# A change to a kernel

A Trainium2 kernel in raw Bass. Each change is traced through the code before it is run; then its result is given, and at the end why.

## The inputs

From the reference program:

~~~python
kernel_name = 'mk_decoder_postln_d2_seqx_r4_9e2a17'
~~~

The reference program's inputs, by name, type and shape:

~~~text
x: float32 [16, 128, 256]
ctx_512: float32 [16, 128, 128]
itok_BxS2xS_0_7: int32 [16, 128, 128]
L0_attn_w_attn: float32 [256, 768]
L0_attn_b_attn: float32 [768]
L0_attn_w_proj: float32 [256, 256]
L0_attn_b_proj: float32 [256]
L0_xattn_proj_in: float32 [8, 512, 256]
L0_xattn_proj_out: float32 [8, 256, 512]
L0_ffn_q_w: float32 [256, 256]
L0_ffn_k_w: float32 [256, 256]
L0_ffn_v_w: float32 [256, 256]
L0_ffn_out_w: float32 [256, 256]
L0_ffn_gate_w: float32 [256, 256]
L0_ffn_gate_b: float32 [256]
L0_ffn_scale_w: float32 [16, 16]
L0_ffn_n1_g: float32 [256]
L0_ffn_n1_b: float32 [256]
L0_ffn_n2_g: float32 [256]
L0_ffn_n2_b: float32 [256]
L0_ffn_moe_gate_w: float32 [256, 8]
L0_ffn_moe_gate_b: float32 [8]
L0_ffn_w1: float32 [8, 256, 512]
L0_ffn_b1: float32 [8, 512]
L0_ffn_ln_g: float32 [8, 512]
L0_ffn_ln_b: float32 [8, 512]
L0_ffn_w2: float32 [8, 512, 256]
L0_ffn_b2: float32 [8, 256]
L0_ffn_res_scale: float32 [8]
L1_attn_w_qkv: float32 [768, 256]
L1_attn_w_out: float32 [256, 256]
L1_attn_b_out: float32 [256]
L1_xattn_Wq: float32 [256, 256]
L1_xattn_bq: float32 [256]
L1_xattn_Wk: float32 [128, 256]
L1_xattn_bk: float32 [256]
L1_xattn_Wv: float32 [128, 256]
L1_xattn_bv: float32 [256]
L1_xattn_Wo: float32 [256, 256]
L1_xattn_bo: float32 [256]
L1_ffn_router_w: float32 [256, 8]
L1_ffn_w_gate: float32 [8, 256, 128]
L1_ffn_w_up: float32 [8, 256, 128]
L1_ffn_w_down: float32 [8, 128, 256]
L1_ffn_ws_gate: float32 [256, 256]
L1_ffn_ws_up: float32 [256, 256]
L1_ffn_ws_down: float32 [256, 256]
~~~

## The kernel

This version passes the check below. Parts that the changes do not touch are left out, as marked.

~~~python
from contextlib import ExitStack
import concourse.bass as bass
import concourse.mybir as mybir
import numpy as np
F32 = mybir.dt.float32
BF16 = mybir.dt.bfloat16
F32R = mybir.dt.float32r
I32 = mybir.dt.int32
U32 = mybir.dt.uint32
ALU = mybir.AluOpType
ACT = mybir.ActivationFunctionType
AX = mybir.AxisListType
P = 128
NB = 16
D = 256
KT = D // P
H = 16
DK = D // H
HP = 32
HG = P // HP
NG = H // HG
# ... lines 22 to 33 left out
CAUSAL, SCALED, ROTARY, CROSS = range(4)
# ... lines 35 to 40 left out
def wait(eng, sem, value):
    if isinstance(value, int) and value <= 0:
        return
    eng.wait_ge(sem, value)
def attention_steps(eng, stage, step):
    for b in range(3):
        step(at(stage, b), at(stage, b - 1) if b > 0 else None, at(stage, b - 2) if b > 1 else None)
    with eng.Fori(0, (NB - 4) // 2) as j:
        for u in range(2):
            step(*(At(stage, j * 2 + (3 + u - back), j + (3 + u - back) // 2, (3 + u - back) % 2) for back in range(3)))
    step(at(stage, NB - 1), at(stage, NB - 2), at(stage, NB - 3))
    step(None, at(stage, NB - 1), at(stage, NB - 2))
    step(None, None, at(stage, NB - 1))
def program(nc, t, out):
    ctx = ExitStack()
    with ctx:
        def sb(name, shape, dt=F32):
            return ctx.enter_context(nc.sbuf_tensor(name, shape, dt))
        def sem(name):
            return ctx.enter_context(nc.semaphore(name))
        def dram(name, shape, dt=F32):
            return nc.dram_tensor(name, shape, dt).ap()
        x1 = dram("x1_dram", [NB, P, D])
        x2 = dram("x2_dram", [NB, P, D])
        xr = dram("xr_dram", [NB, P, D])
        x3_rows = dram("x3_dram", [TOK, D])
        x3 = x3_rows.rearrange("(b p) d -> b p d", p=P)
        routed = dram("routed_dram", [SLOTS * P, ROW])
        x4 = dram("x4_dram", [NB, P, D])
        x5 = dram("x5_dram", [NB, P, D])
        X_IN = [t["x"], x2, x3, x4]
# ... lines 72 to 77 stand in the diff
        identb = sb("identb", [P, P], BF16)
        maskq = sb("maskq", [P, HG, P], BF16)
# ... lines 80 to 86 stand in the diff
        gatew = sb("gatew", [P, KT, D])
        bqkv = sb("bqkv", [P, 2, 3 * D])
        bout = sb("bout", [P, 4, D])
        scalew = sb("scalew", [P, D])
        gateb = sb("gateb", [P, D])
        n1g = sb("n1g", [P, D])
        n1b = sb("n1b", [P, D])
        w7r = sb("w7r", [P, KT, E])
        wlog = sb("wlog", [P, KT, E])
        blog = sb("blog", [P, E])
        n2g = sb("n2g", [P, D])
        n2b = sb("n2b", [P, D])
        ones = sb("ones", [P, P])
        lower = sb("lower", [P, P])
        ascend = sb("ascend", [P, E])
        descend = sb("descend", [P, E])
        iotas = sb("iotas", [P, E, NB])
        slotn = sb("slotn", [P, SLOTS, E])
        keepmask = sb("keepmask", [P, E, NB])
        loaded = sem("loaded_constants")
        init = sem("init")
        x_loaded = [sem(f"x_loaded_{i}") for i in range(2)]
        x_stored = [sem(f"x_stored_{i}") for i in range(2)]
        xT_made = sem("xT_made")
        qkv_made = sem("qkv_made")
        qkT_made = sem("qkT_made")
        s_made = sem("s_made")
        probsT_made = sem("probsT_made")
        av_made = sem("av_made")
        o_made = sem("o_made")
        attT_made = sem("attT_made")
# ... lines 118 to 128 stand in the diff
        rden_done = sem("rden_done")
        att_kept = sem("att_kept")
        res_done = sem("res_done")
        ln_step = sem("ln_step")
        ln_done = sem("ln_done")
        xb_done = sem("xb_done")
        rstd_done = sem("rstd_done")
        kdiag_cleared = sem("kdiag_cleared")
        passed = sem("passed")
        lin_step = sem("lin_step")
        tanh_done = sem("tanh_done")
        fac_done = sem("fac_done")
        gate_made = sem("gate_made")
        gz_done = sem("gz_done")
        gth_done = sem("gth_done")
        gated_done = sem("gated_done")
        gatedT_made = sem("gatedT_made")
        gatedT_kept = sem("gatedT_kept")
        n1_step = sem("n1_step")
        big_loaded = sem("big_loaded")
        e_loaded = [sem(f"e_loaded_{g}") for g in range(NGR)]
        e_ctx = sem("e_ctx")
        e_wloaded = sem("e_wloaded")
        e_stored = sem("e_stored")
        e_xT_made = sem("e_xT_made")
        e_gate_made = sem("e_gate_made")
# ... lines 155 to 226 left out
        start = ExitStack()
        maskf = start.enter_context(nc.sbuf_tensor("maskf", [P, P], F32))
        consts = [(ident, t["ident"]), (maskf, t["maskq"]), (cosb, t["cos"]), (sinb, t["sin"]), (wqkv, t["wqkv"]), (wo, t["wo"]), (gatew, t["gatew"]),
                  (wlog, t["wlog"]), (w7r, t["w7r"]), (ones, t["ones"]), (lower, t["lower"])]
        rows = [(bqkv[:, 0, :], t["b_qkv0"]), (bqkv[:, 1, :], t["b_qkv3"]), (bout[:, 0, :], t["b_o0"]),
                (bout[:, 2, :], t["b_o2"]), (bout[:, 3, :], t["b_o3"]), (scalew[:], t["scale_w"]),
                (gateb[:], t["gate_b"]), (n1g[:], t["n1_g"]), (n1b[:], t["n1_b"]),
                (n2g[:], t["n2_g"]), (n2b[:], t["n2_b"]), (blog[:], t["b_log"]), (descend[:], t["descend"]), (ascend[:], t["ascend"]),
                (iotas[:].rearrange("p e b -> p (e b)"), t["iotas"]), (slotn[:].rearrange("p s e -> p (s e)"), t["slotn"]),
                (keepmask[:].rearrange("p e b -> p (e b)"), t["keepmask"])]
        LOADED = 16 * (len(consts) + len(rows))
        with nc.Block() as block:
            @block.sync
            def _(sp):
                for dst, src in consts:
                    sp.dma_start(dst[:], src).then_inc(loaded, 16)
                for dst, src in rows:
                    sp.dma_start(dst, src.partition_broadcast(P)).then_inc(loaded, 16)
                sp.wait_ge(loaded, LOADED)
            @block.vector
            def _(dve):
                dve.wait_ge(loaded, LOADED)
                dve.tensor_copy(identb[:], ident[:])
                dve.tensor_copy(maskq[:], maskf[:].unsqueeze(1).broadcast_to([P, HG, P]))
            @block.gpsimd
# ... lines 252 to 264 stand in the diff
                                   (f_xres, 1), (f_xT_made, KT), (f_res, GB), (f_done, GB), (f_stored, 16), (f_xT_kept, 1), (f_wB_kept, 1),
                                   (f_silu, 1), (f_lo, 1), (f_hid, 3), (f_o_made, 2), (f_logit_made, 1), (f_wB_made, 1), (f_exp, 1)):
                    pool.sem_inc(s_, credit)
        start.close()
        def attention(stage, prefetch):
            scope = ExitStack()
            def sb(name, shape, dt=F32):
                return scope.enter_context(nc.sbuf_tensor(f"{name}_{stage}", shape, dt))
            x = [sb(f"x_{i}", [P, D]) for i in range(2)]
# ... lines 274 to 281 stand in the diff
            oT = sb("oT", [P, NG, P])
            rden = sb("rden", [P, H])
            att = sb("att", [P, D])
            attT = sb("attT", [P, KT, P])
            y = sb("y", [P, D])
            stats = sb("stats", [P, 6])
            mv = sb("mv", [P, 2])
            var = sb("var", [P, 1])
            rstd = sb("rstd", [P, 1])
            xo = [sb(f"xo_{i}", [P, D]) for i in range(2)]
            tmpa = sb("tmpa", [P, 2 * D])
            tmpb = sb("tmpb", [P, 2 * D])
            lin = sb("lin", [P, H])
            tanh_q = sb("tanh_q", [P, H])
            fac = sb("fac", [P, H])
            gz = sb("gz", [P, D])
            gth = sb("gth", [P, D])
            gated = sb("gated", [P, D])
            TL, TR = TB[:, 0:D], TB[:, D:2 * D]
            def attention_sp(sp, stage):
                src, dst = X_IN[stage], X_OUT[stage]
                def load(a):
                    wait(sp, xT_made, a.n - 1)
                    wait(sp, xb_done, a.n - 1)
                    sp.dma_start(x[a.p][:], src[bass.ds(a.b, 1)].rearrange("a p n -> (a p) n")).then_inc(x_loaded[a.p], 16)
                    if stage == CROSS:
# ... lines 308 to 312 left out
                    load(at(stage, b))
                with sp.Fori(0, (NB - 4) // 2) as j:
                    for u in range(2):
                        load(At(stage, j * 2 + (3 + u), j + 1 + u, 1 - u))
                        store(At(stage, j * 2 + u, j, u))
                load(at(stage, NB - 1))
                for b in range(NB - 4, NB):
                    store(at(stage, b))
                for i in range(2):
                    sp.wait_ge(x_stored[i], 16 * (NB // 2) * (stage + 1) + 16)
            def x_count(a, stage):
                return (a.half + 1) * (32 if stage == CROSS else 16) + 16 * (NB // 2) * stage
            def keep_kT(copy, r):
                rows = slice(HP * r, HP * (r + 1))
                return copy(kdiag[rows, :, r, :], QKB[rows, :].rearrange("p (g k) -> p g k", g=NG))
            def attention_pe(pe, stage):
                def transposes(dst, src_of, n, inc):
                    for k in range(n):
                        ins = pe.transpose(dst[:, k * P:(k + 1) * P], src_of(k), ident[:])
                    ins.then_inc(inc, 1)
                def step(a, c, l):
                    if l and stage == SCALED:
                        pe.wait_ge(attT_kept, l.n + 1)
                        wait(pe, res_done, l.n)
                        for k in range(KT):
                            ins = pe.matmul(TR, attT[:, k, :], gatew[:, k, :], start=k == 0, stop=k == KT - 1)
# ... lines 339 to 345 stand in the diff
                    if c:
                        probs_to_keys(c, 0)
                        probs_to_keys(c, 1)
                    if a:
                        pe.wait_ge(xT_kept, a.n + 1)
                        wait(pe, probs_kept, 4 * a.n - 1)
                        if stage == CROSS:
                            for k in range(KT):
                                pe.matmul(QKB[:, 0:D], xT[:, k, :], wqkv[:, stage, k, 0:D], start=k == 0, stop=k == KT - 1)
                            pe.matmul(QKB[:, D:2 * D], xT[:, KT, :], wqkv[:, stage, 0, D:2 * D], start=True, stop=True).then_inc(qkv_made, 1)
                            pe.matmul(VB[:, 0:D], xT[:, KT, :], wqkv[:, stage, 0, 2 * D:3 * D], start=True, stop=True).then_inc(qkv_made, 1)
                        else:
                            for k in range(KT):
                                ins = pe.matmul(QKB[:], xT[:, k, :], wqkv[:, stage, k, 0:2 * D], start=k == 0, stop=k == KT - 1)
                            ins.then_inc(qkv_made, 1)
                            for k in range(KT):
                                ins = pe.matmul(VB[:, 0:D], xT[:, k, :], wqkv[:, stage, k, 2 * D:3 * D], start=k == 0, stop=k == KT - 1)
                            ins.then_inc(qkv_made, 1)
                    if l and stage == SCALED:
                        pe.wait_ge(gated_done, l.b + 1)
                        transposes(TL, lambda k: gated[:, k * P:(k + 1) * P], KT, gatedT_made)
                    if c:
                        weighted_values(c, 0)
                        probs_to_keys(c, 2)
# ... lines 370 to 379 stand in the diff
                        if stage == SCALED:
                            pe.wait_ge(gatedT_kept, l.b + 1)
                        for k in range(KT):
                            ins = pe.matmul(TR, attT[:, k, :], wo[:, stage, k, :], start=k == 0, stop=k == KT - 1)
                        ins.then_inc(proj_made, 1)
                    if c:
                        weighted_values(c, 2)
                        weighted_values(c, 3)
                    if a:
                        scores(a, 0)
                        scores(a, 1)
                    if c:
                        pe.wait_ge(oT_kept, c.n + 1)
                        wait(pe, res_done, c.n)
                        transposes(TB, lambda k: oT[:, k, :], NG, o_made)
                    if a:
                        scores(a, 2)
                    if c:
                        pe.wait_ge(att_kept, c.n + 1)
                        transposes(TL, lambda k: att[:, k * P:(k + 1) * P], KT, attT_made)
                    if a:
# ... lines 401 to 407 stand in the diff
                        wait(pe, probs_kept, 4 * a.n + (0, -2, None, 1)[g])
# ... lines 409 to 415 stand in the diff
                    transposes(PTB[g % 2], lambda r: probs[g][:, r, :], HG, probsT_made)
                def weighted_values(c, g):
                    if g == 0:
                        wait(pe, oT_kept, c.n)
                        pe.wait_ge(v_kept, c.n + 1)
                    pe.wait_ge(probsT_kept, 4 * c.n + g + 1)
                    for r in range(HG):
                        ins = pe.matmul(OTB[HP * r:HP * (r + 1), g * P:(g + 1) * P], v[c.p][:, HG * g + r, :],
                                        probsT[g % 2][:, r, :], start=True, stop=True, skip_group_check=True)
                    ins.then_inc(av_made, 1)
                attention_steps(pe, stage, step)
            def attention_act(act, stage):
                def softmax_numerators(a, g):
                    act.wait_ge(max_kept, 4 * a.n + g + 1)
                    wait(act, probsT_made, 4 * a.n + g - 3)
                    for r in range(HG):
                        ins = act.activation(probs[g][:, r, :], SB[g][:, r * P:(r + 1) * P], ACT.Exp, bias=negmax[:, g, r:r + 1])
                    ins.then_inc(probs_kept, 1)
                def step(a, c, l):
                    if c:
                        softmax_numerators(c, 2)
                    if a:
                        act.wait_ge(xT_made, a.n + 1)
                        wait(act, qkv_made, 2 * a.n)
                        n = KT + 1 if stage == CROSS else KT
                        act.copy(xT[:, 0:n, :], VB[:, 0:n * P]).then_inc(xT_kept, 1)
                    if c:
                        softmax_numerators(c, 3)
                    if l and stage == SCALED:
                        act.wait_ge(gz_done, l.b + 1)
                        wait(act, gated_done, l.b)
                        act.activation(gth[:], gz[:], ACT.Tanh, scale=0.5).then_inc(gth_done, 1)
                        act.wait_ge(gatedT_made, l.b + 1)
                        act.mul(attT[:], TL, 0.5).then_inc(gatedT_kept, 1)
                    if a and stage == SCALED:
                        act.wait_ge(lin_step, 2 * a.b + 2)
# ... lines 452 to 463 stand in the diff
                        act.copy(oT[:], OTB[:]).then_inc(oT_kept, 1)
                    if a:
                        softmax_numerators(a, 0)
                        softmax_numerators(a, 1)
                    if c:
                        act.wait_ge(attT_made, c.n + 1)
                        wait(act, proj_made, c.n)
                        act.copy(attT[:], TL).then_inc(attT_kept, 1)
                act.wait_ge(kdiag_cleared, stage + 1)
                attention_steps(act, stage, step)
            def attention_dve(dve, stage):
                def step(a, c, l):
                    if l and stage == SCALED:
                        dve.wait_ge(gate_made, l.b + 1)
                        wait(dve, gth_done, l.b)
                        dve.tensor_tensor(gz[:], TR, gateb[:], ALU.add).then_inc(gz_done, 1)
                    if c:
                        keep_probs(c, 0)
                    if l and stage == SCALED:
                        dve.wait_ge(gth_done, l.b + 1)
                        wait(dve, gatedT_made, l.b)
                        dve.scalar_tensor_tensor(gated[:], gth[:], 1.0, att[:], ALU.add, ALU.mult).then_inc(gated_done, 1)
                    if c:
# ... lines 487 to 494 stand in the diff
                            dve.tensor_tensor(heads, made, bias, ALU.add).then_inc(qk_kept, 1)
                            keep_values(a)
                        if stage == SCALED:
# ... lines 498 to 509 stand in the diff
                            tb = tmpb[:].rearrange("p (h c d) -> p h c d", h=2 * H, c=2)
                            half = DK // 2
                            dve.tensor_tensor(tmpa[:].rearrange("p (h d) -> p h d", d=half), QKB[:].rearrange("p (h d) -> p h d", d=half),
                                              cosb[:].unsqueeze(1).broadcast_to([P, 4 * H, half]), ALU.mult).then_inc(rope_step, 1)
                            for i in range(2):
# ... lines 515 to 528 stand in the diff
                            keep_kT(dve.tensor_copy, r).then_inc(kT_kept[1], 1)
                    if l:
                        statistics(l)
                    if a:
                        row_max(a, 0)
                        row_max(a, 1)
                    if c:
                        dve.wait_ge(o_made, c.n + 1)
                        made = TB[:].rearrange("p (h d) -> p h d", h=H)
                        wait(dve, att_kept, c.n)
                        dve.reciprocal(rden[:], made[:, :, DK]).then_inc(rden_done, 1)
                        dve.wait_ge(rden_done, c.n + 1)
                        wait(dve, attT_made, c.n)
                        if stage == SCALED:
                            wait(dve, gated_done, c.b)
                        dve.tensor_tensor(att[:].rearrange("p (h d) -> p h d", h=H), made[:, :, 0:DK],
                                          rden[:].unsqueeze(2).broadcast_to([P, H, DK]), ALU.mult).then_inc(att_kept, 1)
                    if a:
                        row_max(a, 2)
                    if l:
                        normalise(l)
                    if a:
                        row_max(a, 3)
                def keep_values(a):
                    dve.wait_ge(qkv_made, 2 * a.n + 2)
                    wait(dve, av_made, 4 * a.n - 4)
                    made = VB[:, 0:D].rearrange("p (h d) -> p h d", h=H)
                    if stage == CAUSAL or stage == CROSS:
                        bias = bqkv[:, 0 if stage == CAUSAL else 1, 2 * D:3 * D].rearrange("p (h d) -> p h d", h=H)
                        dve.tensor_tensor(v[a.p][:, :, 0:DK], made, bias, ALU.add).then_inc(v_kept, 1)
                    else:
                        dve.tensor_copy(v[a.p][:, :, 0:DK], made).then_inc(v_kept, 1)
# ... lines 561 to 563 left out
                    dve.tensor_copy(probsT[g % 2][:].rearrange("p r q -> p (r q)"), PTB[g % 2][:]).then_inc(probsT_kept, 1)
                def row_max(a, g):
                    dve.wait_ge(s_made, 4 * a.n + g + 1)
                    dve.tensor_reduce(negmax[:, g, :], SB[g][:].rearrange("p (r k) -> p r k", r=HG),
                                      AX.X, ALU.max, negate=True).then_inc(max_kept, 1)
                def statistics(l):
                    dve.wait_ge(proj_made, l.n + 1)
                    dve.wait_ge(xb_done, l.n + 1)
                    wait(dve, ln_done, l.n)
                    dve.tensor_tensor(y[:], TR, xb[l.p][:], ALU.add).then_inc(res_done, 1)
                    dve.wait_ge(res_done, l.n + 1)
                    dve.bn_stats(stats[:], y[:]).then_inc(ln_step, 1)
                    dve.wait_ge(ln_step, 3 * l.n + 1)
                    dve.sem_inc(passed, 1)
                    dve.bn_aggr(mv[:], stats[:]).then_inc(ln_step, 1)
                    dve.wait_ge(ln_step, 3 * l.n + 2)
                    dve.tensor_scalar(var[:], mv[:, 1:2], EPS, None, ALU.add).then_inc(ln_step, 1)
                def normalise(l):
                    dve.wait_ge(rstd_done, l.n + 1)
                    stored = l.half * 16 + 16 * (NB // 2) * stage + 16
                    wait(dve, x_stored[l.p], stored)
                    if stage == SCALED:
                        dve.tensor_scalar(tmpb[:, 0:D], y[:], mv[:, 0:1], rstd[:], ALU.subtract, ALU.mult).then_inc(n1_step, 1)
                        dve.wait_ge(n1_step, 2 * l.b + 1)
                        dve.tensor_tensor(tmpb[:, D:2 * D], tmpb[:, 0:D], n1g[:], ALU.mult).then_inc(n1_step, 1)
                        dve.wait_ge(n1_step, 2 * l.b + 2)
# ... lines 590 to 596 stand in the diff
                def step(a, c, l):
                    if a:
                        pool.wait_ge(x_loaded[a.p], x_count(a, stage))
                        wait(pool, res_done, a.n - 1)
                        pool.tensor_tensor(xb[a.p][:], x[a.p][:], bout[:, stage, :], ALU.add).then_inc(xb_done, 1)
                    if l:
                        pool.wait_ge(ln_step, 3 * l.n + 3)
                        wait(pool, ln_done, l.n)
                        pool.tensor_tensor(rstd[:], var[:], minus_half[:, 0:1], ALU.pow).then_inc(rstd_done, 1)
                attention_steps(pool, stage, step)
            with nc.Block() as block:
                @block.sync
                def _(sp):
                    attention_sp(sp, stage)
                @block.tensor
                def _(pe):
                    attention_pe(pe, stage)
                @block.scalar
                def _(act):
                    for dst, src in prefetch:
                        act.dma_start(dst[:], src).then_inc(big_loaded, 16)
                    attention_act(act, stage)
                @block.vector
                def _(dve):
                    attention_dve(dve, stage)
                @block.gpsimd
# ... lines 623 to 628 left out
        def experts0():
            scope = ExitStack()
            def sb(name, shape, dt=F32):
                return scope.enter_context(nc.sbuf_tensor(name, shape, dt))
# ... lines 633 to 653 left out
            with nc.Block() as block:
# ... lines 655 to 675 left out
                def _(pool):
                    def split(e, i, last):
                        pool.wait_ge(e_o_made, last)
                        for k, (high, low) in enumerate(((wah, wal), (wbh, wbl))):
# ... lines 680 to 683 left out
                            pool.tensor_tensor(flat(low[i][:]), w_raw[:], flat(high[i][:].bitcast(F32)), ALU.subtract).then_inc(e_wlo, 1)
# ... lines 685 to 692 left out
                def _(pe):
                    def gates(m, i):
                        pe.wait_ge(e_masked, m + 1)
                        pe.wait_ge(e_gate_kept, m + 1)
                        pe.matmul(bank[6][:], ones[:], masked[i % 2][:], start=True, stop=True).then_inc(e_gate_made, 1)
                    def first(m, e, i):
# ... lines 699 to 702 left out
                        for c in range(HC):
                            z = bank[4 + c % 2]
# ... lines 705 to 711 left out
                    def second(m, i):
# ... lines 713 to 716 left out
                        for b in range(GB):
                            o = bank[2 * (i % 2) + b // 2][:, (b % 2) * D:(b % 2 + 1) * D]
# ... lines 719 to 724 left out
                    for g in range(NGR):
                        pe.wait_ge(e_loaded[g], 16)
                        for k in range(KT):
                            n = g * KT + k
                            wait(pe, e_xTl, n - 3)
                            for b in range(GB):
                                ins = pe.transpose(bank[n % 4][:, b * P:(b + 1) * P], acc[:, g * GB + b, k * P:(k + 1) * P], ident[:])
# ... lines 732 to 743 left out
                def _(act):
                    def keep_gates(m, i):
                        act.wait_ge(e_gate_made, m + (1 + GATE_C))
                        act.wait_ge(e_tmp, m * HC + (TMP_C - HC))
                        act.copy(gateB[i % 2][:], bank[6][:]).then_inc(e_gate_kept, 1)
                    for n in range(KT * NGR):
                        act.wait_ge(e_xT_made, n + 1)
                        act.copy(xTh[:, n % KT, cols(n // KT)], bank[n % 4][:]).then_inc(e_xTh, 1)
                    act.wait_ge(e_gate_made, 1 + GATE_C)
                    act.copy(gateB[0][:], bank[6][:]).then_inc(e_gate_kept, 1)
                    with act.Fori(0, E // 2) as j:
                        for i in range(STEP):
                            m = j * STEP + i
                            act.wait_ge(e_o_made, m + (O_C - 1))
                            for c in range(HC):
                                act.wait_ge(e_tmp, m * HC + (c + 1 + TMP_C))
                                act.copy(hidh[i % 2][:, c, :], hidden[c % 2][:]).then_inc(e_hi, 1)
                            keep_gates(m + 1, i + 1)
                @block.vector
                def _(dve):
# ... lines 764 to 768 left out
                    def gated(m, i, c):
                        dve.wait_ge(e_z_made, m * HC + (c + 1))
                        dve.wait_ge(e_lo, m * HC + (c - 1 + LO_C))
                        dve.scalar_tensor_tensor(hidden[c % 2][:], bank[4 + c % 2][:], 0.0, gateB[i % 2][:],
                                                 ALU.max, ALU.mult).then_inc(e_tmp, 1)
                    def low(m, i, c):
                        dve.wait_ge(e_hi, m * HC + (c + 1))
                        dve.tensor_tensor(hidl[i % 2][:, c, :], hidden[c % 2][:], hidh[i % 2][:, c, :].bitcast(F32), ALU.subtract).then_inc(e_lo, 1)
                    def add(m, i, h):
# ... lines 778 to 781 left out
                        dve.tensor_tensor(flat(acc[:, b:b + 2, :]), flat(acc[:, b:b + 2, :]), bank[2 * (i % 2) + h][:], ALU.add).then_inc(e_acc, 1)
                    for u in range(2):
                        dve.memset(number[u][:], float(u)).then_inc(e_number, 1)
                    for n in range(KT * NGR):
                        dve.wait_ge(e_xTh, n + 1)
                        dve.tensor_tensor(xTl[:, n % KT, cols(n // KT)], bank[n % 4][:], xTh[:, n % KT, cols(n // KT)].bitcast(F32),
                                          ALU.subtract).then_inc(e_xTl, 1)
# ... lines 789 to 828 left out
                    for b in range(NB):
                        dve.tensor_scalar(acc[:, b, :], acc[:, b, :], mvg[:, b, 0:1], rstdg[:, b:b + 1],
                                          ALU.subtract, ALU.mult).then_inc(e_done, 1)
            scope.close()
        def routing(posu, meta, se):
            scope = ExitStack()
            def sb(name, shape, dt=F32):
                return scope.enter_context(nc.sbuf_tensor(name, shape, dt))
# ... lines 837 to 840 left out
            with nc.Block() as block:
# ... lines 842 to 852 left out
                def _(pool):
# ... lines 854 to 857 left out
                    pool.dma_start(routed.rearrange("(s p) r -> p s r", p=P),
                                   fill[:].unsqueeze(1).broadcast_to([P, SLOTS, ROW])).then_inc(filled, 16)
# ... lines 860 to 864 left out
                def _(pe):
                    with pe.Fori(0, NGR // 2) as j:
                        for u in range(2):
                            pe.wait_ge(r_loaded[u], j * 16 + 16)
                            pe.wait_ge(r_xT_kept, j * 4 + (2 * u + 1))
                            for k in range(KT):
                                for b in range(GB):
                                    ins = pe.transpose(bank[2 * u + k][:, b * P:(b + 1) * P], xin[u][:, b, k * P:(k + 1) * P], ident[:])
# ... lines 873 to 875 left out
                            for b in range(GB):
                                for k in range(KT):
                                    ins = pe.matmul(bank[4 + u][:, b * E:(b + 1) * E], xinT[u][:, k, b * P:(b + 1) * P], wlog[:, k, :],
# ... lines 879 to 881 left out
                def _(act):
                    with act.Fori(0, NGR // 2) as j:
                        for u in range(2):
                            for k in range(KT):
                                act.wait_ge(r_xT_made, j * 4 + (2 * u + k + 1))
                                act.wait_ge(r_logit_made, j * 2 + (u + 1))
                                act.copy(xinT[u][:, k, :], bank[2 * u + k][:]).then_inc(r_xT_kept, 1)
                @block.vector
                def _(dve):
                    with dve.Fori(0, NGR // 2) as j:
                        for u in range(2):
                            dve.wait_ge(r_logit_made, j * 2 + (u + 3))
                            dve.tensor_tensor(lg[:, bass.ds((j * 2 + u) * GB, GB), :], bank[4 + u][:, 0:GB * E].rearrange("p (b e) -> p b e", b=GB),
                                              blog[:].unsqueeze(1).broadcast_to([P, GB, E]), ALU.add).then_inc(r_logit_kept, 1)
# ... lines 896 to 904 left out
            over = lambda a: a[:].unsqueeze(2).broadcast_to([P, NB, E])
            down = descend[:].unsqueeze(1).broadcast_to([P, NB, E])
            with nc.Block() as block:
                @block.vector
                def _(dve):
# ... lines 910 to 927 left out
                    link(dve.tensor_tensor(diff[:], v2[:], v1[:], ALU.subtract))
# ... lines 929 to 936 left out
                    link(dve.tensor_copy(flat(tot), bank[1][:, 0:E * NB]))
                    link(dve.tensor_tensor_scan(flat(upto), flat(keepmask), flat(tot), 0.0, ALU.mult, ALU.add))
                    link(dve.tensor_tensor(full[:], upto[:, :, NB - 1].unsqueeze(2).broadcast_to([P, E, NB]), iotas[:], ALU.is_gt))
                    link(dve.tensor_reduce(tiles[:], full[:], AX.X, ALU.add))
                    link(dve.tensor_tensor_scan(cum[:], ones[:, 0:E], tiles[:], 0.0, ALU.mult, ALU.add))
                    link(dve.tensor_tensor(base0[:], cum[:], tiles[:], ALU.subtract))
                    link(dve.tensor_scalar(base[:], base0[:], float(P), None, ALU.mult))
                    link(dve.tensor_tensor(flat(p1), bank[0][:, 0:E * NB], flat(upto), ALU.add))
                    link(dve.tensor_tensor(flat(p2), flat(p1), flat(tot), ALU.subtract))
                    link(dve.tensor_tensor(p3[:], p2[:], base[:].unsqueeze(2).broadcast_to([P, E, NB]), ALU.add))
# ... lines 947 to 949 left out
                    link(dve.tensor_tensor(started[:], slotn[:], cum[:].unsqueeze(1).broadcast_to([P, SLOTS, E]), ALU.is_ge))
                    link(dve.tensor_reduce(sef[:], started[:], AX.X, ALU.add))
                    link(dve.tensor_scalar(se[:], sef[:], float(E - 1), None, ALU.min))
# ... lines 953 to 957 left out
                def _(pe):
                    pe.wait_ge(r_step, R_ONEHOT)
                    pe.matmul(bank[0][:, 0:E * NB], lower[:], flat(onehot), start=True, stop=True).then_inc(r_rank, 1)
                    pe.matmul(bank[1][:, 0:E * NB], ones[:], flat(onehot), start=True, stop=True).then_inc(r_rank, 1)
            rowt = [sb(f"rowt_{i}", [P, ROW]) for i in range(2)]
            idx = [sb(f"idx_{i}", [P, 1], U32) for i in range(2)]
            with nc.Block() as block:
# ... lines 965 to 976 left out
                def _(dve):
                    def put(b, i):
                        dve.tensor_copy(rowt[i][:, 2 * D:ROW].unsqueeze(1), meta[:, bass.ds(b, 1), :]).then_inc(row_meta, 1)
# ... lines 980 to 999 left out
        def slots(se, wa, wb):
            scope = ExitStack()
            def sb(name, shape, dt=F32):
                return scope.enter_context(nc.sbuf_tensor(name, shape, dt))
# ... lines 1004 to 1019 left out
            HB, HTB, OB, XB = bank[0:2], bank[2:4], bank[4:6], bank[6]
# ... lines 1021 to 1030 left out
            with nc.Block() as block:
# ... lines 1032 to 1117 left out
                def _(act):
                    def step(x, a, c, d):
# ... lines 1120 to 1126 left out
                        if x:
# ... lines 1128 to 1130 left out
                            act.copy(xTt[:], XB[:, 0:D]).then_inc(t_xT_kept, 1)
                    steps(act, step)
                @block.vector
                def _(dve):
# ... lines 1135 to 1145 left out
                    def step(x, a, c, d):
# ... lines 1147 to 1152 left out
                        if d:
                            end = chain(t_end, d[0] * 6)
                            dve.wait_ge(t_rs2, d[0] + 1)
                            end(lambda: dve.tensor_scalar(nrm[:], res[:], mv2[:, 0:1], rs2[:], ALU.subtract, ALU.mult))
# ... lines 1157 to 1185 left out
                        if a:
# ... lines 1187 to 1189 left out
                            dve.tensor_scalar(hn[m % 2][:], hb[:], mvt[:, 0:1], rs1[:], ALU.subtract, ALU.mult).then_inc(t_hn, 1)
                        if c:
                            middle(lambda: dve.bn_stats(st2[:], res[:]))
                        if d:
# ... lines 1194 to 1196 left out
                            dve.tensor_scalar(z[m % 2][:], w3[:], mv3[:, 0:1], rs3[:], ALU.subtract, ALU.mult).then_inc(t_z, 1)
# ... lines 1198 to 1203 left out
        def experts1(w7g, w7u, w7d):
            scope = ExitStack()
            def sb(name, shape, dt=F32):
                return scope.enter_context(nc.sbuf_tensor("f_" + name, shape, dt))
# ... lines 1208 to 1228 left out
            over = lambda a: a[:].unsqueeze(2).broadcast_to([P, GB, E])
            up = ascend[:].unsqueeze(1).broadcast_to([P, GB, E])
            SHARED = UNITS - E
            GBANK, UBANK, WBANK, XBANK = bank[4], bank[5], bank[6], bank[7]
            with nc.Block() as block:
# ... lines 1234 to 1251 left out
                def _(pool):
                    for k in range(UNITS):
# ... lines 1254 to 1260 left out
                        for i, (raw, high, low) in enumerate(parts):
                            pool.wait_ge(f_whi, 3 * k + i + 1)
                            pool.tensor_tensor(low, raw, high.bitcast(F32), ALU.subtract).then_inc(f_wlo, 1)
# ... lines 1264 to 1272 left out
                def _(pe):
                    with pe.Fori(0, NGR) as g:
# ... lines 1275 to 1288 left out
                        def spread(k):
# ... lines 1290 to 1293 left out
                            for b in range(GB):
                                ins = pe.transpose(WBANK[:, b * P:(b + 1) * P], wts[:, b, e:e + 1].broadcast_to([P, P]), ident[:])
                            ins.then_inc(f_wB_made, 1)
                        def out_product(k):
# ... lines 1298 to 1301 left out
                            for b in range(GB):
                                o, w = bank[b][:, 0:D], slice(b * P, (b + 1) * P)
# ... lines 1304 to 1327 left out
                def _(act):
                    with act.Fori(0, NGR) as g:
                        for k in range(KT):
                            act.wait_ge(f_xT_made, g * KT + (k + 1 + KT))
                            act.wait_ge(f_o_made, g * UNITS + 2)
                            act.copy(xgT[:, k, :], XBANK[:]).then_inc(f_xT_kept, 1)
                        act.wait_ge(f_step, g * ROUTER + 3)
                        act.activation(es[:], sh[:], ACT.Exp).then_inc(f_exp, 1)
                        for k in range(UNITS):
# ... lines 1337 to 1339 left out
                            if k + 1 >= SHARED and k + 1 < UNITS:
                                act.wait_ge(f_wB_made, g * E + (k + 1 - SHARED + 2))
                                act.copy(wB[(k + 1) % 2][:], WBANK[:]).then_inc(f_wB_kept, 1)
                            act.wait_ge(f_hid, g * UNITS + (k + 4))
                            act.wait_ge(f_o_made, g * UNITS + (k + 1))
                            act.copy(hidh[k % 2][:], hid[k % 2][:]).then_inc(f_hi, 1)
                @block.vector
                def _(dve):
                    with dve.Fori(0, NGR) as g:
# ... lines 1349 to 1353 left out
                        def low(k):
                            dve.wait_ge(f_hi, g * UNITS + (k + 1))
                            dve.wait_ge(f_o_made, g * UNITS + (k + 1))
                            dve.tensor_tensor(hidl[k % 2][:], hid[k % 2][:], hidh[k % 2][:].bitcast(F32), ALU.subtract).then_inc(f_lo, 1)
                        for k in range(KT):
# ... lines 1359 to 1362 left out
                            dve.tensor_tensor(xTl[:, k, :], xgT[:, k, :], xTh[:, k, :].bitcast(F32), ALU.subtract).then_inc(f_split, 1)
# ... lines 1364 to 1366 left out
                        link(dve.tensor_tensor(sh[:], lg[:], over(mx), ALU.subtract))
# ... lines 1368 to 1403 left out
                        for b in range(GB):
                            dve.tensor_tensor(yg[:, b, :], bank[b][:, 0:D], xres[:, b, :], ALU.add).then_inc(f_res, 1)
# ... lines 1406 to 1417 left out
                        for b in range(GB):
                            dve.tensor_scalar(xog[:, b, :], yg[:, b, :], mvg[:, b, 0:1], rstdg[:, b:b + 1],
                                              ALU.subtract, ALU.mult).then_inc(f_done, 1)
            scope.close()
        attention(CAUSAL, [])
# ... lines 1423 to 1438 left out
def host_layout(inputs):
# ... lines 1440 to 1453 left out
    inv_freq = (1.0 / 10000.0 ** (np.arange(0, DK, 2, dtype=np.float32) / DK)).astype(np.float32)
# ... lines 1455 to 1463 left out
    par = np.concatenate([g["L0_ffn_ln_g"].reshape(E, HC, P).transpose(0, 2, 1), g["L0_ffn_ln_b"].reshape(E, HC, P).transpose(0, 2, 1),
                          np.broadcast_to(g["L0_ffn_res_scale"][:, None, None], (E, P, 1))], 2)
# ... lines 1466 to 1499 left out
~~~

## The check

Each version is built for the chip and then run in the instruction-level simulator with its race detector on. The run must end, and the outputs must be finite and agree with the reference within bounds. A version can fail by a data race, a semaphore race, a deadlock, NaN or inf, wrong values, a read of memory that it has not written, or a refusal by the build. The simulator fills memory that was never written with NaN and refuses most reads of bytes that still belong to an earlier tile.

## Change 1, to the kernel above

~~~diff
--- before.py
+++ after.py
@@ -72,6 +72,7 @@
         X_OUT = [x1, xr, x4, x5]
         bank = [ctx.enter_context(nc.psum_tensor(f"bank{i}", [P, 512], F32)) for i in range(8)]
         QKB, VB, OTB, TB = bank[0], bank[1], bank[2], bank[3]
+        QLB = bank[5]
         SB = [bank[4], bank[5], QKB, bank[4]]
         PTB = [bank[6], bank[7]]
         ident = sb("ident", [P, P])
@@ -80,7 +81,6 @@
         minus_half = sb("minus_half", [P, NB])
         cosb = sb("cosb", [P, DK // 2])
         sinb = sb("sinb", [P, 2, DK // 2])
-        qk = sb("qk", [P, 2, H, HP])
         v = [sb(f"v_{i}", [P, H, HP]) for i in range(2)]
         wqkv = sb("wqkv", [P, 4, KT, 3 * D])
         wo = sb("wo", [P, 4, KT, D])
@@ -118,11 +118,13 @@
         proj_made = sem("proj_made")
         xT_kept = sem("xT_kept")
         probs_kept = sem("probs_kept")
+        high_kept = sem("high_kept")
         qT_kept = sem("qT_kept")
         kT_kept = [sem(f"kT_kept_{i}") for i in range(2)]
         oT_kept = sem("oT_kept")
         attT_kept = sem("attT_kept")
         qk_kept = sem("qk_kept")
+        low_kept = sem("low_kept")
         v_kept = sem("v_kept")
         max_kept = sem("max_kept")
         probsT_kept = sem("probsT_kept")
@@ -252,13 +254,12 @@
             def _(pool):
                 pool.memset(minus_half[:], -0.5).then_inc(init, 1)
                 pool.memset(bout[:, 1, :], 0.0).then_inc(init, 1)
-                pool.memset(qk[:], 0.0).then_inc(init, 1)
                 for i in range(2):
                     pool.memset(v[i][:], 0.0).then_inc(init, 1)
-                pool.wait_ge(init, 5)
+                pool.wait_ge(init, 4)
                 for i in range(2):
                     pool.memset(v[i][:, :, DK:DK + 1], 1.0).then_inc(init, 1)
-                pool.wait_ge(init, 7)
+                pool.wait_ge(init, 6)
                 for s_, credit in ((x_stored[0], 16), (x_stored[1], 16), (t_y, 14), (e_o_made, 2), (e_gate_made, 2), (e_gate_kept, 1),
                                    (e_tmp, 2), (e_lo, 2), (e_acc, 8), (e_wlo, 2),
                                    (r_xT_kept, 1), (r_logit_kept, 1), (r_logit_made, 2),
@@ -274,8 +275,10 @@
             cx = [sb(f"cx_{i}", [P, P]) for i in range(2)]
             xb = [sb(f"xb_{i}", [P, D]) for i in range(2)]
             xT = sb("xT", [P, KT + 1, P])
-            qT = sb("qT", [P, NG, P])
-            kdiag = sb("kdiag", [P, NG, HG, P])
+            qk = sb("qk", [P, 2, H, DK])
+            kparts, qhigh, qlow = (sb(n, [P, H, 2, DK], F32R) for n in ("kparts", "qhigh", "qlow"))
+            qhT, qlT = (sb(n, [P, NG, P], F32R) for n in ("qhT", "qlT"))
+            kdiag = sb("kdiag", [P, NG, HG, P], F32R)
             negmax = sb("negmax", [P, NG, HG])
             probs = [sb(f"probs_{g}", [P, HG, P]) for g in range(NG)]
             probsT = [sb(f"probsT_{i}", [P, HG, P]) for i in range(2)]
@@ -339,7 +342,7 @@
                         ins.then_inc(gate_made, 1)
                     if a:
                         pe.wait_ge(x_loaded[a.p], x_count(a, stage))
-                        wait(pe, qT_kept, a.n)
+                        wait(pe, qT_kept, 2 * a.n)
                         if stage == CROSS:
                             pe.transpose(VB[:, KT * P:(KT + 1) * P], cx[a.p][:], ident[:])
                         transposes(VB, lambda k: x[a.p][:, k * P:(k + 1) * P], KT, xT_made)
@@ -370,10 +373,15 @@
                         weighted_values(c, 1)
                         probs_to_keys(c, 3)
                     if a:
-                        pe.wait_ge(qk_kept, a.n + 1)
-                        transposes(QKB, lambda g: qk[:, 1, HG * g:HG * (g + 1), :], NG, qkT_made)
+                        def heads(q):
+                            return lambda g: q[:, HG * g:HG * (g + 1)].bitcast(F32).rearrange("p h a d -> p (h a d)")
+                        pe.wait_ge(low_kept, 2 * a.n + 1)
+                        transposes(QKB, heads(kparts), NG, qkT_made)
                         pe.wait_ge(v_kept, a.n + 1)
-                        transposes(VB, lambda g: qk[:, 0, HG * g:HG * (g + 1), :], NG, qkT_made)
+                        pe.wait_ge(high_kept, 2 * a.n + 2)
+                        transposes(VB, heads(qhigh), NG, qkT_made)
+                        pe.wait_ge(low_kept, 2 * a.n + 2)
+                        transposes(QLB, heads(qlow), NG, qkT_made)
                     if l:
                         pe.wait_ge(attT_kept, l.n + 1)
                         wait(pe, res_done, l.n)
@@ -401,7 +409,7 @@
                         scores(a, 3)
                 def scores(a, g):
                     if g == 0:
-                        pe.wait_ge(qT_kept, a.n + 1)
+                        pe.wait_ge(qT_kept, 2 * a.n + 2)
                         for i in range(2):
                             pe.wait_ge(kT_kept[i], 2 * a.n + 2)
                     if g != 2:
@@ -409,7 +417,8 @@
                     s = SB[g]
                     if stage == CAUSAL:
                         pe.matmul(s[:], identb[:], maskq[:], start=True, stop=False)
-                    pe.matmul(s[:], qT[:, g, :], kdiag[:, g], start=stage != CAUSAL, stop=True).then_inc(s_made, 1)
+                    pe.matmul(s[:], qhT[:, g, :], kdiag[:, g], start=stage != CAUSAL, stop=False)
+                    pe.matmul(s[:], qlT[:, g, :], kdiag[:, g], start=False, stop=True).then_inc(s_made, 1)
                 def probs_to_keys(c, g):
                     pe.wait_ge(probs_kept, 4 * c.n + g + 1)
                     wait(pe, probsT_kept, 4 * c.n + g - 1)
@@ -452,12 +461,18 @@
                         wait(act, fac_done, a.b)
                         act.activation(tanh_q[:], lin[:], ACT.Tanh, scale=0.5).then_inc(tanh_done, 1)
                     if a:
-                        act.wait_ge(qkT_made, 2 * a.n + 1)
+                        act.wait_ge(qk_kept, a.n + 1)
+                        wait(act, qkT_made, 3 * a.n)
+                        act.copy(kparts[:, :, 0, :], qk[:, 1]).then_inc(high_kept, 1)
+                        act.copy(qhigh[:], qk[:, 0].unsqueeze(2).broadcast_to([P, H, 2, DK])).then_inc(high_kept, 1)
+                        act.wait_ge(qkT_made, 3 * a.n + 1)
                         wait(act, s_made, 4 * a.n)
                         for r in range(HG // 2):
                             keep_kT(act.copy, r).then_inc(kT_kept[0], 1)
-                        act.wait_ge(qkT_made, 2 * a.n + 2)
-                        act.mul(qT[:], VB[:], float(DK) ** -0.5).then_inc(qT_kept, 1)
+                        act.wait_ge(qkT_made, 3 * a.n + 2)
+                        act.mul(qhT[:], VB[:], float(DK) ** -0.5).then_inc(qT_kept, 1)
+                        act.wait_ge(qkT_made, 3 * a.n + 3)
+                        act.mul(qlT[:], QLB[:], float(DK) ** -0.5).then_inc(qT_kept, 1)
                     if c:
                         act.wait_ge(av_made, 4 * c.n + 4)
                         wait(act, o_made, c.n)
@@ -487,8 +502,8 @@
                         keep_probs(c, 1)
                     if a:
                         dve.wait_ge(qkv_made, 2 * a.n + 1)
-                        wait(dve, qkT_made, 2 * a.n)
-                        heads = qk[:, :, :, 0:DK]
+                        wait(dve, low_kept, 2 * a.n)
+                        heads = qk[:]
                         made = QKB[:].rearrange("p (a h d) -> p a h d", a=2, h=H)
                         if stage == CAUSAL or stage == CROSS:
                             bias = bqkv[:, 0 if stage == CAUSAL else 1, 0:2 * D].rearrange("p (a h d) -> p a h d", a=2, h=H)
@@ -498,12 +513,12 @@
                             dve.tensor_tensor(tmpa[:, 0:D], QKB[:, 0:D], scalew[:], ALU.mult).then_inc(lin_step, 1)
                             dve.wait_ge(lin_step, 2 * a.b + 1)
                             dve.tensor_reduce(lin[:], tmpa[:, 0:D].rearrange("p (h d) -> p h d", h=H), AX.X, ALU.add).then_inc(lin_step, 1)
-                            dve.tensor_copy(qk[:, 1, :, 0:DK], QKB[:, D:2 * D].rearrange("p (h d) -> p h d", h=H))
+                            dve.tensor_copy(qk[:, 1], QKB[:, D:2 * D].rearrange("p (h d) -> p h d", h=H))
                             keep_values(a)
                             dve.wait_ge(tanh_done, a.b + 1)
                             dve.tensor_scalar(fac[:], tanh_q[:], 1.0, None, ALU.add).then_inc(fac_done, 1)
                             dve.wait_ge(fac_done, a.b + 1)
-                            dve.tensor_tensor(qk[:, 0, :, 0:DK], QKB[:, 0:D].rearrange("p (h d) -> p h d", h=H),
+                            dve.tensor_tensor(qk[:, 0], QKB[:, 0:D].rearrange("p (h d) -> p h d", h=H),
                                               fac[:].unsqueeze(2).broadcast_to([P, H, DK]), ALU.mult).then_inc(qk_kept, 1)
                         if stage == ROTARY:
                             made4 = QKB[:].rearrange("p (h c d) -> p h c d", h=2 * H, c=2)
@@ -515,14 +530,21 @@
                                 dve.tensor_tensor(tb[:, :, i, :], made4[:, :, 1 - i, :],
                                                   sinb[:, i, :].unsqueeze(1).broadcast_to([P, 2 * H, half]), ALU.mult).then_inc(rope_step, 1)
                             dve.wait_ge(rope_step, 3 * a.b + 3)
-                            dve.tensor_tensor(qk[:].rearrange("p a h d -> p (a h) d")[:, :, 0:DK], tmpa[:].rearrange("p (h d) -> p h d", d=DK),
+                            dve.tensor_tensor(qk[:].rearrange("p a h d -> p (a h) d"), tmpa[:].rearrange("p (h d) -> p h d", d=DK),
                                               tmpb[:].rearrange("p (h d) -> p h d", d=DK), ALU.add).then_inc(qk_kept, 1)
                             keep_values(a)
+                    if a:
+                        dve.wait_ge(high_kept, 2 * a.n + 1)
+                        wait(dve, qkT_made, 3 * a.n)
+                        dve.tensor_tensor(kparts[:, :, 1, :], qk[:, 1], kparts[:, :, 0, :].bitcast(F32), ALU.subtract).then_inc(low_kept, 1)
+                        dve.wait_ge(high_kept, 2 * a.n + 2)
+                        dve.tensor_tensor(qlow[:], qk[:, 0].unsqueeze(2).broadcast_to([P, H, 2, DK]), qhigh[:].bitcast(F32),
+                                          ALU.subtract).then_inc(low_kept, 1)
                     if c:
                         keep_probs(c, 2)
                         keep_probs(c, 3)
                     if a:
-                        dve.wait_ge(qkT_made, 2 * a.n + 1)
+                        dve.wait_ge(qkT_made, 3 * a.n + 1)
                         wait(dve, s_made, 4 * a.n)
                         dve.sem_inc(passed, 1)
                         for r in range(HG // 2, HG):
@@ -590,7 +612,7 @@
                         dve.tensor_tensor(xo[l.p][:], tmpb[:, D:2 * D], n1b[:], ALU.add).then_inc(ln_done, 1)
                     else:
                         dve.tensor_scalar(xo[l.p][:], y[:], mv[:, 0:1], rstd[:], ALU.subtract, ALU.mult).then_inc(ln_done, 1)
-                dve.memset(kdiag[:].rearrange("p g r k -> p (g r k)"), 0.0).then_inc(kdiag_cleared, 1)
+                dve.memset(kdiag[:].bitcast(F32).rearrange("p g r k -> p (g r k)"), 0.0).then_inc(kdiag_cleared, 1)
                 dve.wait_ge(kdiag_cleared, stage + 1)
                 attention_steps(dve, stage, step)
             def attention_pool(pool, stage):
~~~

### Trace

1. Hunks in order.
   - `QLB = bank[5]` is a new name for the bank that is also `SB[1]`.
   - The global `qk` [P,2,H,HP] goes, and a scoped `qk` [P,2,H,DK] comes.
   - New semaphores are `high_kept` and `low_kept`.
   - The `init` thresholds go from 5/7 to 4/6.
   - `kparts`, `qhigh`, `qlow`, `qhT`, `qlT` and `kdiag` are F32R.
   - PE: `qT_kept` counts 2 per block, `qkT_made` counts 3, and scores become two matmuls.
   - ACT writes the high parts and two scaled transposes.
   - DVE writes compact `qk` and the low parts, and the memset of `kdiag` goes through a bitcast.

2. Setup. The increments before the first wait are `minus_half`, `bout` and two `v`, which makes 4. Two more for the ones columns make 6. Both thresholds match. The removed `qk` memset had zeroed columns 16..31 of each head, so does anything still read such a pad? `qk` is now DK wide, and each stage writes both halves before `qk_kept`. `kparts` index 0 comes from ACT and index 1 from DVE. `qhigh` and `qlow` are written whole. No unwritten byte reaches a transpose.

3. Space. Each of `qk`, `kparts`, `qhigh`, `qlow`, `qhT`, `qlT` takes 2048 B per partition, 12288 in all. `qT` (2048) and the old `qk` (4096) leave. The net is +6144 B in attention and −4096 B in the other phases. The prefetched buffers are in left-out lines, so the total cannot be formed.

4. Shapes and arithmetic. `q[:, HG * g:HG * (g + 1)]` is [P,4,2,16], and flattened it is 128 columns. Head r therefore lands on rows 32r..32r+31, 16 high then 16 low. `keep_kT` copies exactly `rows = slice(HP * r, HP * (r + 1))`. With `qhigh` repeated twice, qhT·kdiag gives qh·kh + qh·kl, and qlT adds ql·kh + ql·kl. The factor 16**-0.5 is 0.25, exact. The sum is the full product to nearly fp32.

5. Accumulation. For CAUSAL: the mask matmul has start=True, the high matmul start=False, the low one start=False, stop=True. For other stages the high matmul starts. Each group owns its bank, and nothing else writes that bank between. `has_written` bits, as the Trainium skill's PSUM page describes them, are cleared once by the starting matmul and the rest add. `s_made` sits on the last matmul, and that page has PE matmuls completing in program order, so it covers the read of `qhT` too.

6. Operand legality. `qk[:, 0].unsqueeze(2).broadcast_to([P, H, 2, DK])` has three free dims with steps 16, 0, 1. The Trainium skill's page on DVE operands gives `tensor_tensor` three 3-D patterns, and the partition count is carried apart. It fits. ACT and DVE writing F32R, and reading it through `.bitcast(F32)`, already occur in the expert phases. New is `dve.memset(kdiag[:].bitcast(F32)...` into a tile that PE later reads as F32R. Could the build ask that every writer of an F32R operand round? Zero is exact in any rounding, and the Trainium skill does not say whether such a demand exists. This stays a residual risk, not a finding.

7. Is bank 5 free when `transposes(QLB, heads(qlow), ...)` writes it? Its earlier readers are `row_max(a-1,1)` and `softmax_numerators(a-1,1)`. PE has passed `wait(pe, probs_kept, 4 * a.n - 1)` in the same step. For a.n = 1 that is 3: groups 0, 1, 2 of block 0 are done. For a.n = 20 it is 79 = 4·19+3. The max precedes its softmax through `max_kept`. The reverse direction: `scores(a, 1)` overwrites bank 5 after `scores(a, 0)` waited for `qT_kept, 2 * a.n + 2`, so ACT has read QLB. Closed on both sides.

8. QKB and VB. The k transposes overwrite QKB after `low_kept, 2 * a.n + 1`, which follows `high_kept`, which follows `qk_kept`, after the DVE reads. In SCALED, `tensor_copy(qk[:, 1], ...)` carries no increment, but a later DVE instruction raises `qk_kept`, and the skill's PSUM page calls VectorE's queue strict FIFO. FIFO issue alone is not completion, yet that later instruction also follows `wait_ge(tanh_done, ...)`, `fac` and its `fac_done` wait, with `keep_values` between, and the DVE page's DRAIN holds a next op until the pipe empties, with earlier starts possible for ops not held. These intervening ops leave no realistic overlap. VB is overwritten after `v_kept`, with `xT_kept` earlier. The next block's x transposes wait `qT_kept, 2 * a.n`, both scalings of the previous block.

9. Reuse of the SBUF parts. ACT writes `kparts` and `qhigh` after `qkT_made, 3 * a.n`: for a.n = 1 that is 3, all three transposes of block 0. The third followed `low_kept` 2, so the DVE reads of the highs are over. DVE rewrites `qk` after `wait(dve, low_kept, 2 * a.n)`; the last low op followed `high_kept` 2, so ACT's reads are over. DVE writes its lows after `qkT_made, 3 * a.n`. `qhT`, `qlT` and `kdiag` are rewritten after `s_made, 4 * a.n`.

10. Semaphore counts at a.n = 0. ACT makes `high_kept` 1, 2. DVE makes `low_kept` 1, 2. PE makes `qkT_made` 1, 2, 3. ACT waits 1, 2, 3 and DVE waits 1. `qT_kept` reaches 2, which scores await. At a.n = 63 the last values are 128, 128, 192, 128. Each semaphore has one incrementing engine, so no foreign increment can satisfy a wait.

11. Is there a cycle? In a middle step DVE stops at `high_kept` before `keep_probs(c, 2)`. ACT reaches the high copies after `softmax_numerators(c, 3)`, whose max came in the previous step and whose `probsT_made` threshold, 4·c.n, belongs to the block before. PE, before its `low_kept` wait, needs `probsT_kept` up to 2, given by `keep_probs(c, 0)` and `(c, 1)`, both ahead of the low parts on DVE. PE's `weighted_values(c, 2)` comes after the transposes and needs `keep_probs(c, 2)`, which by then can run. In SCALED, ACT's `gatedT_made` wait is met by PE right after QKV, from `gated_done`, ahead of `qk` on DVE. The next trip repeats, and the last two steps have no a. No cycle.

12. Weighing. No ordering, count or shape fault was found. The riskiest new access is the QLB write into bank 5, closed by `wait(pe, probs_kept, 4 * a.n - 1)` and by the `2 * a.n + 2` wait in `scores`. What remains is the unseen space total and the bitcast memset of an F32R operand at the build. The forecast is a pass.

Verdict before the run: it passes the check (chance of passing: 82 in 100).

### Result

The version passed the check.

## Why change 1 passed

A near version failed with a data race:

~~~text
RaceCondition: Single-core race (core 0)
READ(qhigh_0) without proper synchronization with prior op WRITE(qhigh_0) which is Activation instruction #3, but this READ is only synchronized with Activation instructions through #2.
Prior Instruction I-886 : ACT TensorCopy out=[dt.float32r@qhigh_0_set:[[512, 128], [1, 512]]] in=[dt.float32@qk_0_set:[[512, 128], [16, 16], [0, 2], [1, 16]]]  update:S[high_kept]++1
[cut]
~~~

From that version to this one:

~~~diff
--- before.py
+++ after.py
@@ -379,4 +379,5 @@
                         transposes(QKB, heads(kparts), NG, qkT_made)
                         pe.wait_ge(v_kept, a.n + 1)
+                        pe.wait_ge(high_kept, 2 * a.n + 2)
                         transposes(VB, heads(qhigh), NG, qkT_made)
                         pe.wait_ge(low_kept, 2 * a.n + 2)
~~~

The easiest place to break is the second transpose group, `transposes(VB, heads(qhigh), NG, qkT_made)`. ACT writes `kparts` and then `qhigh`, each with `high_kept`; PE must see the second copy complete. The line that keeps this right is `pe.wait_ge(high_kept, 2 * a.n + 2)`.

The earlier waits do not cover it. `low_kept, 2 * a.n + 1` comes from a DVE subtraction that followed only `high_kept, 2 * a.n + 1`, the `kparts` copy. `v_kept` is raised by `keep_values(a)`, ahead of the DVE wait on that copy. `low_kept, 2 * a.n + 2` would imply both copies, but stands after the transposes.

The near version lacks exactly that line. Its message names the write, I-886, as the ACT copy into `qhigh_0`, "Activation instruction #3", with the read "only synchronized with Activation instructions through #2". In the first block ACT's order is likely the `xT` copy, `kparts`, `qhigh`. The reader's id is cut; the differing line makes the PE transpose the likely reader.

The deciding rule comes from the message: a read on another engine, with no barrier between it and the write, needs a wait chain that covers that very write. The skill's overview agrees that engines run in parallel and meet only through semaphores. The near version on a chip: not run.

The trace in hindsight. The forecast was right, but no step tested PE's wait on `high_kept`. Step 8 followed `low_kept` and `v_kept` for the banks, step 9 the reuse of `qhigh`, and step 10 listed the counts without this reader; the first read of `qhigh` stayed unclosed.

Step 5 is false in "Each group owns its bank": `SB = [bank[4], bank[5], QKB, bank[4]]` gives groups 0 and 3 the same bank. They follow in turn, group 3 after `probs_kept` reaches `4 * a.n + 1`.

Step 8's "no realistic overlap" was a guess. Step 3's total rested on left-out lines. The pass settles, for the build and simulator, the space and the bitcast memset of `kdiag`.

To carry over. When one engine writes two buffers in turn under one semaphore and another engine reads both, trace for each read which count its waits imply; a wait chained through a third engine may cover only the first write.
